# A change to a kernel

A Trainium2 kernel in raw Bass. Each change is traced through the code before it is run; then its result is given, and at the end why.

## The inputs

From the reference program:

~~~python
kernel_name = 'mk_cond_resid_d1_seqx_r2_4bcdfd'
_drawn_inputs = setup_inputs
def setup_inputs(seed: int=0):
    np.random.seed(seed)
    _w = jnp.asarray
    def _rec_inputs():
        import jax
        import jax.numpy as jnp
        _rk = jax.random.key(seed)
        x = 4.136e-05 + 0.9999 * jax.random.normal(jax.random.fold_in(_rk, 1), (32, 512, 512), jnp.float32)
        _lenS = 512 - jax.random.randint(jax.random.fold_in(_rk, 7), (32,), 0, max(1, 512 // 4) + 1, jnp.int32)
        _lenS2 = 512 - jax.random.randint(jax.random.fold_in(_rk, 8), (32,), 0, max(1, 512 // 4) + 1, jnp.int32)
        cond_1024 = -0.00608245 + 1.00131 * jax.random.normal(jax.random.fold_in(_rk, 11), (32, 512), jnp.float32)
        return (x, cond_1024)
    x, cond_1024 = _rec_inputs()
    def _L0_cond_setup():
        import jax, jax.numpy as jnp
        import numpy as np
        B, T, D_IN, V_IN, E = (64, 128, 512, 512, 512)
        key = jax.random.key(seed)
        ks = jax.random.split(key, 16)
        s = 0.01
        return {'video': jax.random.normal(ks[0], (B, V_IN), jnp.float32), 'seq': jax.random.normal(ks[1], (B, T, D_IN), jnp.float32), 'W_z': jax.random.normal(ks[2], (D_IN, E), jnp.float32) * s, 'U_z': jax.random.normal(ks[3], (E, E), jnp.float32) * s, 'C_z': jax.random.normal(ks[4], (V_IN, E), jnp.float32) * s, 'b_z': jnp.zeros((E,), jnp.float32), 'W_r': jax.random.normal(ks[5], (D_IN, E), jnp.float32) * s, 'U_r': jax.random.normal(ks[6], (E, E), jnp.float32) * s, 'C_r': jax.random.normal(ks[7], (V_IN, E), jnp.float32) * s, 'b_r': jnp.zeros((E,), jnp.float32), 'W': jax.random.normal(ks[8], (D_IN, E), jnp.float32) * s, 'U': jax.random.normal(ks[9], (E, E), jnp.float32) * s, 'C': jax.random.normal(ks[10], (V_IN, E), jnp.float32) * s, 'b': jnp.zeros((E,), jnp.float32)}
    _L0_cond_all = _L0_cond_setup()
    _L0_cond_in = {k: v for k, v in _L0_cond_all.items() if k in ('W_z', 'U_z', 'C_z', 'b_z', 'W_r', 'U_r', 'C_r', 'b_r', 'W', 'U', 'C', 'b')}
    del _L0_cond_all
    return {'x': x, 'cond_1024': cond_1024, 'L0_cond_W_z': _L0_cond_in['W_z'], 'L0_cond_U_z': _L0_cond_in['U_z'], 'L0_cond_C_z': _L0_cond_in['C_z'], 'L0_cond_b_z': _L0_cond_in['b_z'], 'L0_cond_W_r': _L0_cond_in['W_r'], 'L0_cond_U_r': _L0_cond_in['U_r'], 'L0_cond_C_r': _L0_cond_in['C_r'], 'L0_cond_b_r': _L0_cond_in['b_r'], 'L0_cond_W': _L0_cond_in['W'], 'L0_cond_U': _L0_cond_in['U'], 'L0_cond_C': _L0_cond_in['C'], 'L0_cond_b': _L0_cond_in['b']}
def setup_inputs(seed=0):
    import zlib
    import numpy as np
    out = dict(_drawn_inputs(seed))
    spreads = {'L0_cond_b_z': (0.0, 0.8), 'L0_cond_b_r': (0.0, 0.8), 'L0_cond_b': (0.0, 0.1)}
    factors = {'L0_cond_W_z': 3.823,
     'L0_cond_U_z': 8.0,
     'L0_cond_C_z': 4.656,
     'L0_cond_W_r': 8.0,
     'L0_cond_U_r': 8.0,
     'L0_cond_C_r': 8.0}
    for name, (base, spread) in spreads.items():
        noise = np.random.default_rng([zlib.crc32(name.encode()), seed]).standard_normal(out[name].shape)
        drawn = base * np.exp(spread * noise) if base else spread * noise
        out[name] = jnp.asarray(drawn.astype(out[name].dtype))
    for name, factor in factors.items():
        out[name] = (out[name] * factor).astype(out[name].dtype)
    return out
~~~

## The kernel

This version passes the check below.

~~~python
import concourse.bass as bass
from concourse import mybir
from contextlib import ExitStack
def conditioned_gru_residual_kernel(nc, x, cond, W_z, U_z, C_z, b_z, W_r, U_r, C_r, b_r, W_h, U_h, C_h, b_h, out):
    f32, f16, bf16, i32 = mybir.dt.float32, mybir.dt.float16, mybir.dt.bfloat16, mybir.dt.int32
    ALU, ACT, AX = mybir.AluOpType, mybir.ActivationFunctionType, mybir.AxisListType
    B, T, D = x.shape
    E = U_z.shape[1]
    P = 128
    J = P // B
    Q = P // B
    N = E // J
    G = 3
    R, Z, C = 0, 1, 2
    BANK = 512
    SET = 4
    BLOCK = 8
    BODY = 8
    BUFS = 4
    OUTS = 2
    STEPS = BLOCK * BODY
    PASSES = T // STEPS
    SLOTS = 4
    HALVES = 2
    PARTS = ((0, 0), (0, 1), (1, 0))
    GROUPS = Q * len(PARTS)
    BEFORE_C = 3
    PE_SLOT, DVE_SLOT = 0, 8
    BY_QUEUE = {nc.sync.engine: (0, 2), nc.scalar.engine: (1, 3)}
    POW = 14
    LEAST = 2.0 ** -60
    SETS = T // SET
    TOTAL_STEP, POWER_STEP, DOWN_STEP = 0, 1, 2
    SUM_STEP, WHOLE_STEP, HIGH_STEP, TURN_AHEAD = 0, 1, 2, 3
    UZ, UR = G, G + 1
    SPLITS = (R, Z, C, UR, UZ)
    GATES = 2
    W_GATES, W_C, U_GATES = 0, 1, 2
    SCALES = ((R, Z), (C,), (UZ, UR))
    SCALE_OF = {g: k for k, group in enumerate(SCALES) for g in group}
    assert D == E and J * N == E and Q * B == N and T % STEPS == 0
    x_rows = x.rearrange("b (n t) (j e) -> n j b t e", t=BLOCK, j=J)
    out_rows = out.rearrange("b (n t) (j e) -> n j b t e", t=BLOCK, j=J)
    ctx = ExitStack()
    with ctx:
        def sb(name, shape, dt=f32):
            return ctx.enter_context(nc.sbuf_tensor(name, shape, dt))
        def sem(name):
            return ctx.enter_context(nc.semaphore(name))
        u = sb("u", [P, G, Q, E])
        w_stage = sb("w_stage", [P, G, Q, E])
        w = [sb(n, [P, G, Q, E], f16) for n in ("w_hi", "w_lo")]
        uz = [sb(n, [P, Q, E], f16) for n in ("uz_hi", "uz_lo")]
        ur = [sb(n, [P, Q, E], f16) for n in ("ur_hi", "ur_lo")]
        h_hi, h_lo = sb("h_hi", [P, N], f16), sb("h_lo", [P, N], f16)
        gates_up, gates_down, gates_minus = sb("gates_up", [P, 1]), sb("gates_down", [P, 1]), sb("gates_minus", [P, 1])
        c_w = sb("c_w", [P, G, Q, E])
        x_nat = [sb(f"x_nat{n}", [P, BLOCK, N]) for n in range(BUFS)]
        result = [sb(f"result{n}", [P, BLOCK, N]) for n in range(OUTS)]
        x_abs = sb("x_abs", [P, SET * N], bf16)
        x_sum = sb("x_sum", [P, 3])
        x_pow, x_up, x_down = ([sb(f"{n}{k}", [P, c]) for k in range(2)] for n, c in (("x_pow", 1), ("x_up", 1), ("x_down", 2)))
        x_whole = [sb(f"x_whole{k}", [P, SET * N]) for k in range(2)]
        table = sb("table", [P, 1])
        x_parts = [sb(f"x_parts{k}", [P, SET * N, 2], f16) for k in range(2)]
        x_t = sb("x_t", [P, SET, N, 2], f16)
        row_sum, all_sum = sb("row_sum", [P, B]), sb("all_sum", [P, B])
        w_top = sb("w_top", [P, len(SPLITS)])
        w_pow, w_up, w_down = (sb(n, [P, len(SCALES)]) for n in ("w_pow", "w_up", "w_down"))
        state = sb("state", [P, SLOTS, N])
        h_t = sb("h_t", [P, N])
        reset = sb("reset", [P, N])
        reset_t = sb("reset_t", [P, N])
        gate_r, gate_z, gate_c = sb("gate_r", [P, N]), sb("gate_z", [P, N]), sb("gate_c", [P, N])
        keep, kept, taken = sb("keep", [P, N]), sb("kept", [P, N]), sb("taken", [P, N])
        cond_nat = sb("cond_nat", [P, N])
        cond_t = sb("cond_t", [P, N])
        bias = sb("bias", [P, G, N])
        base = sb("base", [P, G, N])
        zeros = sb("zeros", [P, BANK], f16)
        banks = [ctx.enter_context(nc.psum_tensor(f"banks{k}", [P, GATES, BANK], f32)) for k in range(2)]
        c_bank = ctx.enter_context(nc.psum_tensor("c_bank", [P, HALVES, BANK], f32))
        p_bank = [ctx.enter_context(nc.psum_tensor(f"p_bank{k}", [P, BANK], f32)) for k in range(2)]
        def cell(k, g):
            return banks[k][:, g, 0:N]
        s_state_zero, s_zeros = sem("s_state_zero"), sem("s_zeros")
        s_cond_in, s_bias_in = sem("s_cond_in"), sem("s_bias_in")
        s_c_in, s_w_in, s_u_in = ([sem(f"{n}{g}") for g in range(G)] for n in ("s_c_in", "s_w_in", "s_u_in"))
        s_cond_t, s_base_mm, s_base, s_bits = sem("s_cond_t"), sem("s_base_mm"), sem("s_base"), sem("s_bits")
        x_in = [sem(f"x_in{n}") for n in range(BUFS)]
        result_out = [sem(f"result_out{n}") for n in range(OUTS)]
        s_row_sum, s_all_sum = sem("s_row_sum"), sem("s_all_sum")
        s_w_top, s_w_total, s_w_link, s_w_up, s_w_hi, s_w_lo = (
            sem(n) for n in ("s_w_top", "s_w_total", "s_w_link", "s_w_up", "s_w_hi", "s_w_lo"))
        h_hi_ready, h_lo_ready, s_gates_scale = sem("h_hi_ready"), sem("h_lo_ready"), sem("s_gates_scale")
        x_whole_ready, x_down_ready = sem("x_whole_ready"), sem("x_down_ready")
        x_summed, x_totaled, x_link, x_scaled = sem("x_summed"), sem("x_totaled"), sem("x_link"), sem("x_scaled")
        x_hi_ready, x_lo_ready, x_t_ready = sem("x_hi_ready"), sem("x_lo_ready"), sem("x_t_ready")
        seeded, c_seeded, projected = sem("seeded"), sem("c_seeded"), sem("projected")
        r_mm, z_mm, c_mm = sem("r_mm"), sem("z_mm"), sem("c_mm")
        r_gate, z_keep, z_gate, c_gate = sem("r_gate"), sem("z_keep"), sem("z_gate"), sem("c_gate")
        reset_ready, reset_t_ready = sem("reset_ready"), sem("reset_t_ready")
        kept_ready, taken_ready = sem("kept_ready"), sem("taken_ready")
        h_ready, h_t_ready, out_ready = sem("h_ready"), sem("h_t_ready"), sem("out_ready")
        def stage_of(g):
            return u[:, Z] if g == UZ else u[:, R] if g == UR else w_stage[:, g]
        def split_of(g, part_):
            return uz[part_][:] if g == UZ else ur[part_][:] if g == UR else w[part_][:, g]
        def half(a):
            return slice(N // HALVES * a, N // HALVES * (a + 1))
        def base_cell(g):
            return c_bank[:, 0, 0:N] if g == C else cell(1, g)
        def half_cols(j, a):
            return slice(N * j + N // HALVES * a, N * j + N // HALVES * (a + 1))
        def in_halves(tile):
            return tile.rearrange("p (a n) -> p a n", a=HALVES)
        def part(j):
            return slice(B * j, B * (j + 1))
        def cols(c):
            return slice(N * c, N * (c + 1))
        def load_weights(queue, tile, source, done):
            rows = source.rearrange("(j q s) e -> j s q e", j=J, q=Q)
            for p in BY_QUEUE[queue.engine]:
                queue.dma_start(tile[part(p)], rows[p]).then_inc(done, 16)
        block = ctx.enter_context(nc.Block())
        @block.sync
        def _(sp):
            def load_x(n, j):
                for p in range(J):
                    sp.dma_start(x_nat[j][part(p)], x_rows[n, p]).then_inc(x_in[j], 16)
            load_weights(sp, w_stage[:, R], W_r, s_w_in[R])
            load_weights(sp, w_stage[:, Z], W_z, s_w_in[Z])
            load_x(0, 0)
            load_weights(sp, w_stage[:, C], W_h, s_w_in[C])
            sp.dma_start(cond_nat[:], cond.rearrange("b (j e) -> j b e", j=J)).then_inc(s_cond_in, 16)
            load_weights(sp, u[:, Z], U_z, s_u_in[Z])
            load_weights(sp, u[:, R], U_r, s_u_in[R])
            for g, b in enumerate((b_r, b_z, b_h)):
                sp.dma_start(bias[:, g], b.rearrange("(j e) -> j e", j=J).unsqueeze(1).to_broadcast([J, B, N])).then_inc(s_bias_in, 16)
            for g, c in enumerate((C_r, C_z, C_h)):
                load_weights(sp, c_w[:, g], c, s_c_in[g])
            load_weights(sp, u[:, C], U_h, s_u_in[C])
            for n in range(1, BUFS):
                load_x(n, n)
            def block_of_steps(i, j, last):
                n = i * BODY + j
                if last and j == BODY - 1:
                    sp.wait_ge(out_ready, T - 1)
                    for p in range(J):
                        sp.dma_start(out_rows[n, p][:, 0:BLOCK - 1], result[j % OUTS][part(p), 0:BLOCK - 1])\
                            .then_inc(result_out[j % OUTS], 16)
                    sp.wait_ge(out_ready, T)
                    sp.dma_start(out_rows[n][:, :, BLOCK - 1], result[j % OUTS][:, BLOCK - 1]).then_inc(result_out[j % OUTS], 16)
                    return
                sp.wait_ge(out_ready, BLOCK * (n + 1) if last else sp.snap(BLOCK * n + BLOCK))
                if not (last and j >= BODY - BUFS):
                    load_x(n + BUFS, j % BUFS)
                for p in range(J):
                    sp.dma_start(out_rows[n, p], result[j % OUTS][part(p)]).then_inc(result_out[j % OUTS], 16)
            with nc.Fori(0, PASSES - 1, engines=[sp.engine], hint_back_edge=True) as i:
                for j in range(BODY):
                    block_of_steps(i, j, False)
            for j in range(BODY):
                block_of_steps(PASSES - 1, j, True)
            for n in range(OUTS):
                sp.wait_ge(result_out[n], 16 * J * (T // BLOCK // OUTS) + (16 if n == OUTS - 1 else 0))
        @block.gpsimd
        def _(pool):
            nc.gpsimd.memset(state[:], 0.0).then_inc(s_state_zero, 1)
            nc.gpsimd.memset(h_t[:], 0.0).then_inc(s_state_zero, 1)
            nc.gpsimd.memset(zeros[:], 0.0).then_inc(s_zeros, 1)
            nc.gpsimd.memset(all_sum[:], 1.0).then_inc(s_all_sum, 1)
            nc.gpsimd.memset(row_sum[:], 0.0).then_inc(s_row_sum, 1)
            for p in range(J):
                pool.wait_ge(s_row_sum, p + 1)
                nc.gpsimd.affine_select(out=row_sum[:], in_=row_sum[:], compare_op=ALU.not_equal, fill=1.0, base=-B * p,
                                        pattern=[[-1, B]], channel_multiplier=1).then_inc(s_row_sum, 1)
            pool.wait_ge(s_state_zero, 2)
            pool.sem_inc(h_t_ready, HALVES)
            def rest_of_x(k, part_of):
                return nc.gpsimd.tensor_tensor(x_parts[k][:, part_of, 1], x_whole[k][:, part_of], x_parts[k][:, part_of, 0],
                                               ALU.subtract)
            pool.wait_ge(x_hi_ready, 1)
            rest_of_x(0, slice(0, SET * N)).then_inc(x_lo_ready, SET)
            def step(i, tt, first, last):
                s = i * STEPS + tt
                j, t = divmod(tt, BLOCK)
                m, c = tt // SET + 1, tt % SET
                now = s + 1 if first or last else pool.snap(s + 1)
                pool.wait_ge(z_keep, now)
                nc.gpsimd.tensor_tensor(kept[:], keep[:], state[:, (tt - 1) % SLOTS], ALU.mult).then_inc(kept_ready, 1)
                if not (last and m == STEPS // SET):
                    if c == 0:
                        sets = i * (STEPS // SET) + (m + 1)
                        pool.wait_ge(x_hi_ready, sets if first or last else pool.snap(sets))
                    rest_of_x(m % 2, cols(c)).then_inc(x_lo_ready, 1)
                o = j % OUTS
                if t == 0 and (j >= OUTS or not first):
                    pool.wait_ge(result_out[o], 16 * J * (i * (BODY // OUTS) + j // OUTS))
                pool.wait_ge(h_ready, HALVES * (s + 1) if first or last else pool.snap(HALVES * s + HALVES))
                if not (last and tt == STEPS - 1):
                    pool.wait_ge(h_lo_ready, HALVES * (s + 2) if first or last else pool.snap(HALVES * s + 2 * HALVES))
                nc.gpsimd.tensor_tensor(result[o][:, t], x_nat[j % BUFS][:, t], state[:, tt % SLOTS], ALU.add)\
                    .then_inc(out_ready, 1)
            for tt in range(STEPS):
                step(0, tt, True, False)
            with nc.Fori(1, PASSES - 1, engines=[pool.engine], hint_back_edge=True) as i:
                for tt in range(STEPS):
                    step(i, tt, False, False)
            for tt in range(STEPS):
                step(PASSES - 1, tt, False, True)
        @block.tensor
        def _(pe):
            def product(out, turned, weights, first=False, halves=None):
                for q in range(Q):
                    if halves is not None and q % (Q // HALVES) == 0:
                        pe.wait_ge(*halves[q * HALVES // Q])
                    for j in range(J):
                        last = nc.tensor.matmul(out[part(j)], turned[:, part(q)], weights[:, q, cols(j)],
                                                start=first and q == 0, stop=q == Q - 1, skip_group_check=True)
                return last
            def candidate_product(halves):
                for h in range(HALVES):
                    pe.wait_ge(*halves[h])
                    qs = range(Q // HALVES * h, Q // HALVES * (h + 1))
                    order = [(q, a) for a in range(HALVES) for q in qs] if h else [(q, a) for q in qs for a in range(HALVES)]
                    for q, a in order:
                        for j in range(J):
                            last = nc.tensor.matmul(c_bank[part(j), a, 0:N // HALVES], reset_t[:, part(q)],
                                                    u[:, C, q, half_cols(j, a)], start=False, stop=q == Q - 1,
                                                    skip_group_check=True)
                        if q == Q - 1:
                            last.then_inc(c_mm, 1)
            def project(k, c, g0, g1):
                for f in range(g0, g1):
                    q, (a, b) = f // len(PARTS), PARTS[f % len(PARTS)]
                    for j in range(J):
                        last = nc.tensor.matmul(p_bank[k][part(j), 0:G * N], x_t[:, c, part(q), a],
                                                w[b][:, :, q, cols(j)], start=f == 0, stop=f == GROUPS - 1,
                                                skip_group_check=True)
                    if f == GROUPS - 1:
                        last.then_inc(projected, 1)
            def total(out, ones, of):
                for n, column in enumerate(of):
                    for j in range(J):
                        last = nc.tensor.matmul(out[part(j)], ones[:], column, start=n == 0, stop=n == len(of) - 1,
                                                skip_group_check=True)
                return last
            def clear_bits(cells):
                nc.tensor.matmul(cells, zeros[:, 0:P], zeros[:, 0:N], start=True, stop=True).then_inc(s_bits, 1)
            def total_x(k, c, of, sets):
                pe.wait_ge(x_summed, sets)
                total(p_bank[k][:, G * N + c:G * N + c + 1], row_sum, [x_sum[:, of:of + 1]]).then_inc(x_totaled, 1)
            def reset_product(out, halves):
                passes = [(h, a, b) for h in range(HALVES) for a in range(2) for b in range(2 - a)]
                for n, (h, a, b) in enumerate(passes):
                    if b == 0:
                        pe.wait_ge((h_hi_ready, h_lo_ready)[a], halves[h])
                    for q in range(Q // HALVES * h, Q // HALVES * (h + 1)):
                        for j in range(J):
                            last = nc.tensor.matmul(out[part(j)], (h_hi, h_lo)[a][:, part(q)], ur[b][:, q, cols(j)],
                                                    start=False, stop=n == len(passes) - 1 and q == Q - 1,
                                                    skip_group_check=True)
                return last
            def update_product(out):
                for a, b in PARTS:
                    for q in range(Q):
                        for j in range(J):
                            last = nc.tensor.matmul(out[part(j)], (h_hi, h_lo)[a][:, part(q)], uz[b][:, q, cols(j)],
                                                    start=False, stop=q == Q - 1, skip_group_check=True)
                return last
            def total_w(k):
                pe.wait_ge(s_w_top, sum(len(group) for group in SCALES[:k + 1]))
                total(banks[0][:, Z, k:k + 1], all_sum, [w_top[:, g:g + 1] for g in SCALES[k]]).then_inc(s_w_total, 1)
            pe.wait_ge(s_all_sum, 1)
            total_w(W_GATES)
            pe.wait_ge(s_w_up, W_GATES + 1)
            total_w(W_C)
            pe.wait_ge(s_row_sum, J + 1)
            for m in range(2):
                total_x(1, m, 1 + m, m + 1)
            pe.wait_ge(s_w_up, W_C + 1)
            total_w(U_GATES)
            pe.wait_ge(s_cond_t, 1)
            for g in range(G):
                pe.wait_ge(s_c_in[g], 16 * Q)
                product(base_cell(g), cond_t, c_w[:, g], first=True).then_inc(s_base_mm, 1)
            pe.wait_ge(s_w_up, U_GATES + 1)
            pe.wait_ge(s_zeros, 1)
            for g in range(GATES):
                clear_bits(cell(0, g))
            clear_bits(c_bank[:, 1, 0:N])
            pe.wait_ge(s_w_hi, G)
            pe.wait_ge(s_w_lo, G)
            for s in range(2):
                pe.wait_ge(x_t_ready, s + 1)
                project(s, s, 0, GROUPS)
            pe.wait_ge(seeded, 1)
            pe.sem_inc(r_mm, 1)
            pe.sem_inc(z_mm, 1)
            pe.wait_ge(c_seeded, 1)
            pe.sem_inc(c_mm, HALVES)
            pe.wait_ge(x_t_ready, 3)
            total_x(TOTAL_STEP % 2, 0, 0, 3)
            project(0, 2, 0, GROUPS)
            pe.wait_ge(s_w_hi, len(SPLITS))
            pe.wait_ge(s_w_lo, len(SPLITS))
            pe.wait_ge(s_u_in[C], 16 * Q)
            def step(m, tt):
                s = m * SET + tt
                c, k = tt % SET, tt % 2
                now = pe.snap(s + 1)
                halves = [pe.snap(HALVES * s + (a + 1)) for a in range(HALVES)]
                pe.wait_ge(seeded, now)
                reset_product(cell(k, R), halves).then_inc(r_mm, 1)
                update_product(cell(k, Z)).then_inc(z_mm, 1)
                pe.wait_ge(c_seeded, now)
                if c == TOTAL_STEP:
                    total_x(TOTAL_STEP % 2, 0, 0, pe.snap(m + (tt // SET + 3)))
                pe.wait_ge(x_t_ready, pe.snap(s + 3))
                project(k, (c + 2) % SET, 0, BEFORE_C)
                candidate_product([(reset_t_ready, a) for a in halves])
                project(k, (c + 2) % SET, BEFORE_C, GROUPS)
            with nc.Fori(0, SETS, engines=[pe.engine], hint_back_edge=True, head_slot={pe.engine: PE_SLOT}) as m:
                for tt in range(1, SET + 1):
                    step(m, tt)
        @block.scalar
        def _(act):
            def set_of(m):
                return x_nat[m // 2 % BUFS][:, m % 2 * SET:(m % 2 + 1) * SET]
            def sum_x(m, c):
                nc.scalar.activation(x_abs[:], set_of(m), ACT.Abs, accum_out=x_sum[:, c:c + 1]).then_inc(x_summed, 1)
            def whole_x(m):
                nc.scalar.activation(x_whole[m % 2][:], set_of(m), ACT.Copy, scale=x_up[m % 2][:]).then_inc(x_whole_ready, 1)
            def high_x(m):
                nc.scalar.activation(x_parts[m % 2][:, :, 0], set_of(m), ACT.Copy, scale=x_up[m % 2][:])\
                    .then_inc(x_hi_ready, 1)
            load_weights(act, w_stage[:, R], W_r, s_w_in[R])
            load_weights(act, w_stage[:, Z], W_z, s_w_in[Z])
            load_weights(act, w_stage[:, C], W_h, s_w_in[C])
            load_weights(act, u[:, Z], U_z, s_u_in[Z])
            load_weights(act, u[:, R], U_r, s_u_in[R])
            act.wait_ge(x_in[0], 16 * J)
            sum_x(0, 1)
            act.wait_ge(x_summed, 1)
            sum_x(1, 2)
            for g, c in enumerate((C_r, C_z, C_h)):
                load_weights(act, c_w[:, g], c, s_c_in[g])
            load_weights(act, u[:, C], U_h, s_u_in[C])
            def high_w(g):
                k = SCALE_OF[g]
                act.wait_ge(s_w_up, k + 1)
                nc.scalar.activation(split_of(g, 0), stage_of(g), ACT.Copy, scale=w_up[:, k:k + 1]).then_inc(s_w_hi, 1)
            high_w(R)
            high_w(Z)
            for m in range(2):
                act.wait_ge(x_scaled, m + 1)
                whole_x(m)
                high_x(m)
            high_w(C)
            high_w(UR)
            high_w(UZ)
            nc.scalar.activation(table[:], w_up[:, 0:1], ACT.Sigmoid)
            act.wait_ge(s_gates_scale, 1)
            def step(i, tt, last, first=False):
                s = i * STEPS + tt
                k = tt % 2
                now = s + 1 if first or last else act.snap(s + 1)
                for a in range(HALVES):
                    act.wait_ge(h_t_ready, HALVES * s + (a + 1) if first or last else act.snap(HALVES * s + (a + 1)))
                    nc.scalar.activation(h_hi[:, half(a)], h_t[:, half(a)], ACT.Copy, scale=2.0 ** POW)\
                        .then_inc(h_hi_ready, 1)
                act.wait_ge(r_mm, now)
                for a in range(HALVES):
                    nc.scalar.activation(gate_r[:, half(a)], banks[k][:, R, half(a)], ACT.Sigmoid, scale=gates_down[:])\
                        .then_inc(r_gate, 1)
                act.wait_ge(z_mm, now)
                nc.scalar.activation(keep[:], cell(k, Z), ACT.Sigmoid, scale=gates_minus[:]).then_inc(z_keep, 1)
                nc.scalar.activation(gate_z[:], cell(k, Z), ACT.Sigmoid, scale=gates_down[:]).then_inc(z_gate, 1)
                if last and tt == STEPS - 1:
                    act.sem_inc(h_hi_ready, HALVES)
                for a in range(HALVES):
                    act.wait_ge(c_mm, HALVES * s + (a + 1) if first or last else act.snap(HALVES * s + (a + 1)))
                    nc.scalar.activation(gate_c[:, half(a)], c_bank[:, a, 0:N // HALVES], ACT.Tanh).then_inc(c_gate, 1)
                def count(v):
                    return v if first or last else act.snap(v)
                def more(sets):
                    return not (last and tt // SET + sets >= STEPS // SET)
                m, t = divmod(tt, SET)
                now_m = i * (STEPS // SET) + m
                if first and tt == 0:
                    act.wait_ge(x_in[1], 16 * J)
                    act.wait_ge(x_summed, 2)
                    sum_x(2, 0)
                if t == SUM_STEP and not more(3):
                    act.sem_inc(x_summed, 1)
                if t == SUM_STEP and more(3):
                    act.wait_ge(x_totaled, count(now_m + 3))
                    if (m + 3) % 2 == 0:
                        b, u_ = divmod((m + 3) // 2, BUFS)
                        act.wait_ge(x_in[u_], count(16 * J * (i * (BODY // BUFS) + b + 1)))
                    sum_x(m + 3, 0)
                if t == WHOLE_STEP and more(2):
                    act.wait_ge(x_scaled, count(now_m + 3))
                    act.wait_ge(x_lo_ready, count(SET * now_m + SET))
                    whole_x(m + 2)
                if t == HIGH_STEP and more(2):
                    act.wait_ge(x_t_ready, count(SET * now_m + SET))
                    high_x(m + 2)
            for tt in range(SET):
                step(0, tt, False, True)
            with nc.Fori(0, PASSES - 1, engines=[act.engine], hint_back_edge=True) as i:
                nc.scalar.activation(table[:], gates_minus[:], ACT.Sigmoid)
                for tt in range(SET, STEPS + SET):
                    step(i, tt, False)
            for tt in range(SET, STEPS):
                step(PASSES - 1, tt, True)
        @block.vector
        def _(dve):
            V = nc.vector
            links = [0]
            def link(op):
                op.then_inc(s_w_link, 1)
                links[0] += 1
                dve.wait_ge(s_w_link, links[0])
            def up_of(out, power, pow_=POW):
                return V.tensor_scalar(out.bitcast(i32), power.bitcast(i32), -1.0, float((254 + pow_) << 23),
                                       ALU.mult, ALU.add)
            def exponent_of(out, power):
                return V.tensor_scalar(out.bitcast(i32), power.bitcast(i32), 0x7F800000, None, ALU.bitwise_and)
            def power_x(k, total, m, count):
                dve.wait_ge(x_totaled, count(m + 1))
                exponent_of(x_pow[k][:], total).then_inc(x_link, 1)
            def least_x(k, m, count):
                dve.wait_ge(x_link, count(2 * m + 1))
                V.tensor_scalar(x_pow[k][:], x_pow[k][:], LEAST, None, ALU.max).then_inc(x_link, 1)
            def up_x(k, m, count):
                dve.wait_ge(x_link, count(2 * m + 2))
                up_of(x_up[k][:], x_pow[k][:]).then_inc(x_scaled, 1)
            def scale_down(k):
                V.tensor_scalar(x_down[k][:], w_down[:, 0:2], x_pow[k][:], None, ALU.mult).then_inc(x_down_ready, 1)
            def turn_x(k, c, sets):
                dve.wait_ge(x_lo_ready, sets)
                V.transpose(x_t[:, c].rearrange("p n a -> p (n a)").bitcast(i32),
                            x_parts[k][:, cols(c)].rearrange("p n a -> p (n a)").bitcast(i32)).then_inc(x_t_ready, 1)
            def seed_gates(k, d):
                V.scalar_tensor_tensor(banks[k][:, :, 0:N], p_bank[k][:, 0:GATES * N].rearrange("p (g n) -> p g n", g=GATES),
                                       x_down[d][:, W_GATES:W_GATES + 1], base[:, 0:GATES], ALU.mult, ALU.add)\
                    .then_inc(seeded, 1)
            def seed_c(k, d):
                V.scalar_tensor_tensor(c_bank[:, :, 0:N // HALVES], in_halves(p_bank[k][:, cols(C)]),
                                       x_down[d][:, W_C:W_C + 1], in_halves(base[:, C]), ALU.mult, ALU.add)\
                    .then_inc(c_seeded, 1)
            def top_of_w(g):
                dve.wait_ge((s_u_in[Z] if g == UZ else s_u_in[R] if g == UR else s_w_in[g]), 16 * J)
                V.tensor_reduce(w_top[:, g:g + 1], stage_of(g), AX.XY, ALU.max, apply_absolute_value=True)\
                    .then_inc(s_w_top, 1)
            def scale_of_w(k):
                dve.wait_ge(s_w_total, k + 1)
                power = w_pow[:, k:k + 1]
                link(V.tensor_copy(power, banks[0][:, Z, k:k + 1]))
                link(exponent_of(power, power))
                link(V.tensor_scalar(power, power, LEAST, None, ALU.max))
                up_of(w_up[:, k:k + 1], power).then_inc(s_w_up, 1)
                link(V.tensor_scalar(w_down[:, k:k + 1], power, 2.0 ** (-2 * POW), None, ALU.mult))
            def rest_of_w(m):
                g = SPLITS[m]
                k = SCALE_OF[g]
                dve.wait_ge(s_w_hi, m + 1)
                flat = [t.rearrange("p q e -> p (q e)") for t in (split_of(g, 1), stage_of(g), split_of(g, 0))]
                V.scalar_tensor_tensor(flat[0], flat[1], w_up[:, k:k + 1], flat[2], ALU.mult, ALU.subtract)\
                    .then_inc(s_w_lo, 1)
            def scales_of_gates():
                link(V.tensor_copy(gates_down[:], w_down[:, U_GATES:U_GATES + 1]))
                link(V.tensor_scalar(gates_minus[:], gates_down[:], -1.0, None, ALU.mult))
                dve.sem_inc(s_gates_scale, 1)
                link(up_of(gates_up[:], w_pow[:, U_GATES:U_GATES + 1], 2 * POW))
                link(V.tensor_scalar(w_down[:, W_GATES:W_GATES + 1], w_down[:, W_GATES:W_GATES + 1], gates_up[:], None,
                                     ALU.mult))
                dve.wait_ge(s_bias_in, 16 * G)
                link(V.tensor_scalar(bias[:, 0:GATES], bias[:, 0:GATES], gates_up[:], None, ALU.mult))
            def bases():
                dve.wait_ge(s_base_mm, GATES)
                V.scalar_tensor_tensor(base[:, 0:GATES], banks[1][:, :, 0:N], gates_up[:], bias[:, 0:GATES], ALU.mult, ALU.add)\
                    .then_inc(s_base, 1)
                dve.wait_ge(s_base_mm, G)
                V.tensor_tensor(base[:, C], base_cell(C), bias[:, C], ALU.add).then_inc(s_base, 1)
            top_of_w(R)
            top_of_w(Z)
            scale_of_w(W_GATES)
            top_of_w(C)
            dve.wait_ge(s_cond_in, 16)
            V.transpose(cond_t[:], cond_nat[:]).then_inc(s_cond_t, 1)
            scale_of_w(W_C)
            dve.wait_ge(x_totaled, 2)
            for m in range(2):
                power_x(m, p_bank[1][:, G * N + m:G * N + m + 1], m, int)
                least_x(m, m, int)
                up_x(m, m, int)
            top_of_w(UZ)
            top_of_w(UR)
            rest_of_w(0)
            scale_of_w(U_GATES)
            rest_of_w(1)
            for c in range(TURN_AHEAD):
                turn_x(0, c, SET)
            rest_of_w(2)
            scales_of_gates()
            scale_down(0)
            bases()
            rest_of_w(3)
            dve.wait_ge(s_base, 2)
            dve.wait_ge(x_down_ready, 1)
            dve.wait_ge(projected, 1)
            seed_gates(0, 0)
            dve.wait_ge(s_bits, GATES + 1)
            def begin(i, tt, last):
                s = i * STEPS + tt
                m, t = divmod(tt, SET)
                now_m = i * (STEPS // SET) + m
                def count(v):
                    return v if last else dve.snap(v)
                now = count(s + 1)
                def more(sets):
                    return not (last and m + sets >= STEPS // SET)
                for a in range(HALVES):
                    dve.wait_ge(h_hi_ready, count(HALVES * s + (a + 1)))
                    V.scalar_tensor_tensor(h_lo[:, half(a)], h_t[:, half(a)], 2.0 ** POW, h_hi[:, half(a)], ALU.mult,
                                           ALU.subtract).then_inc(h_lo_ready, 1)
                seed_c(tt % 2, m % 2)
                if t == POWER_STEP and more(2):
                    dve.wait_ge(projected, count(s + 2))
                    power_x(m % 2, p_bank[TOTAL_STEP % 2][:, G * N:G * N + 1], now_m + 2, count)
                if t == DOWN_STEP and more(1):
                    scale_down((m + 1) % 2)
            def go_on(i, tt, last):
                s = i * STEPS + tt
                m, t = divmod(tt, SET)
                now_m = i * (STEPS // SET) + m
                old, new = state[:, (tt - 1) % SLOTS], state[:, tt % SLOTS]
                def count(v):
                    return v if last else dve.snap(v)
                now = count(s + 1)
                def more(sets):
                    return not (last and m + sets >= STEPS // SET)
                for a in range(HALVES):
                    ready = count(HALVES * s + (a + 1))
                    dve.wait_ge(r_gate, ready)
                    V.tensor_tensor(reset[:, half(a)], gate_r[:, half(a)], old[:, half(a)], ALU.mult).then_inc(reset_ready, 1)
                    dve.wait_ge(reset_ready, ready)
                    V.transpose(reset_t[:, half(a)], reset[:, half(a)]).then_inc(reset_t_ready, 1)
                if t == POWER_STEP and more(2):
                    least_x(m % 2, now_m + 2, count)
                if not (last and tt == STEPS - 1):
                    if t == SET - 1:
                        dve.wait_ge(x_down_ready, count(now_m + 2))
                    dve.wait_ge(projected, count(s + 2))
                    seed_gates((tt + 1) % 2, (tt + 1) // SET % 2)
                if t == POWER_STEP and more(2):
                    up_x(m % 2, now_m + 2, count)
                dve.wait_ge(kept_ready, now)
                if last and tt >= STEPS - TURN_AHEAD:
                    dve.sem_inc(x_t_ready, 1)
                else:
                    ahead_m, c = divmod(tt + TURN_AHEAD, SET)
                    turn_x(ahead_m % 2, c, count(s + (TURN_AHEAD + 1)))
                ready = [count(HALVES * s + (a + 1)) for a in range(HALVES)]
                def take(a):
                    dve.wait_ge(c_gate, ready[a])
                    V.tensor_tensor(taken[:, half(a)], gate_c[:, half(a)], gate_z[:, half(a)], ALU.mult).then_inc(taken_ready, 1)
                def renew(a):
                    dve.wait_ge(taken_ready, ready[a])
                    V.tensor_tensor(new[:, half(a)], taken[:, half(a)], kept[:, half(a)], ALU.add).then_inc(h_ready, 1)
                def turn(a):
                    dve.wait_ge(h_ready, ready[a])
                    V.transpose(h_t[:, half(a)], new[:, half(a)]).then_inc(h_t_ready, 1)
                take(0)
                renew(0)
                take(1)
                turn(0)
                if last and tt == STEPS - 1:
                    dve.sem_inc(seeded, 1)
                    dve.sem_inc(c_seeded, 1)
                    dve.sem_inc(h_lo_ready, HALVES)
                    dve.sem_inc(reset_t_ready, HALVES)
                renew(1)
                turn(1)
            begin(0, 0, True)
            rest_of_w(4)
            with nc.Fori(0, PASSES - 1, engines=[dve.engine], hint_back_edge=True, head_slot={dve.engine: DVE_SLOT}) as i:
                for tt in range(STEPS):
                    go_on(i, tt, False)
                    begin(i, tt + 1, False)
            for tt in range(STEPS):
                go_on(PASSES - 1, tt, True)
                if tt < STEPS - 1:
                    begin(PASSES - 1, tt + 1, True)
_INS = ["x", "cond_1024", "L0_cond_W_z", "L0_cond_U_z", "L0_cond_C_z", "L0_cond_b_z", "L0_cond_W_r", "L0_cond_U_r",
        "L0_cond_C_r", "L0_cond_b_r", "L0_cond_W", "L0_cond_U", "L0_cond_C", "L0_cond_b"]
def kernel(**inputs):
    import numpy as _np
    import concourse.bacc as _bacc
    from concourse import mybir as _mybir
    from concourse.bass_utils import run_bass_kernel_spmd as _run
    nc = _bacc.Bacc("TRN2", target_bir_lowering=False, num_devices=1)
    arrays, args = {}, []
    for name in _INS:
        a = _np.ascontiguousarray(inputs[name])
        arrays[f"in_{name}_dram"] = a
        args.append(nc.dram_tensor(f"in_{name}_dram", a.shape, _mybir.dt.from_np(a.dtype), kind="ExternalInput").ap())
    shape = inputs["x"].shape
    args.append(nc.dram_tensor("out_dram", shape, _mybir.dt.float32, kind="ExternalOutput").ap())
    conditioned_gru_residual_kernel(nc, *args)
    r = _run(nc, [arrays], core_ids=[0])
    return r.results[0]["out_dram"]
~~~

## The check

Each version is built for the chip and then run in the instruction-level simulator with its race detector on. The run must end, and the outputs must be finite and agree with the reference within bounds. A version can fail by a data race, a semaphore race, a deadlock, NaN or inf, wrong values, a read of memory that it has not written, or a refusal by the build. The simulator fills memory that was never written with NaN and refuses most reads of bytes that still belong to an earlier tile.

## Change 1, to the kernel above

~~~diff
--- before.py
+++ after.py
@@ -240,17 +240,17 @@
                                                 skip_group_check=True)
                     if f == GROUPS - 1:
                         last.then_inc(projected, 1)
-            def total(out, ones, of):
+            def total(out, ones, of, first=True):
                 for n, column in enumerate(of):
                     for j in range(J):
-                        last = nc.tensor.matmul(out[part(j)], ones[:], column, start=n == 0, stop=n == len(of) - 1,
+                        last = nc.tensor.matmul(out[part(j)], ones[:], column, start=first and n == 0, stop=n == len(of) - 1,
                                                 skip_group_check=True)
                 return last
             def clear_bits(cells):
                 nc.tensor.matmul(cells, zeros[:, 0:P], zeros[:, 0:N], start=True, stop=True).then_inc(s_bits, 1)
-            def total_x(k, c, of, sets):
+            def total_x(k, c, of, sets, first=True):
                 pe.wait_ge(x_summed, sets)
-                total(p_bank[k][:, G * N + c:G * N + c + 1], row_sum, [x_sum[:, of:of + 1]]).then_inc(x_totaled, 1)
+                total(p_bank[k][:, G * N + c:G * N + c + 1], row_sum, [x_sum[:, of:of + 1]], first).then_inc(x_totaled, 1)
             def reset_product(out, halves):
                 passes = [(h, a, b) for h in range(HALVES) for a in range(2) for b in range(2 - a)]
                 for n, (h, a, b) in enumerate(passes):
@@ -315,11 +315,11 @@
                 reset_product(cell(k, R), halves).then_inc(r_mm, 1)
                 update_product(cell(k, Z)).then_inc(z_mm, 1)
                 pe.wait_ge(c_seeded, now)
-                if c == TOTAL_STEP:
-                    total_x(TOTAL_STEP % 2, 0, 0, pe.snap(m + (tt // SET + 3)))
                 pe.wait_ge(x_t_ready, pe.snap(s + 3))
                 project(k, (c + 2) % SET, 0, BEFORE_C)
                 candidate_product([(reset_t_ready, a) for a in halves])
+                if c == TOTAL_STEP:
+                    total_x(TOTAL_STEP % 2, 0, 0, pe.snap(m + (tt // SET + 3)), False)
                 project(k, (c + 2) % SET, BEFORE_C, GROUPS)
             with nc.Fori(0, SETS, engines=[pe.engine], hint_back_edge=True, head_slot={pe.engine: PE_SLOT}) as m:
                 for tt in range(1, SET + 1):
~~~

### Trace

1. The hunks, in order.
 - `total` gains `first=True`; its start flag becomes `first and n == 0`.
 - `total_x` gains `first=True` and passes it on. This touches column G*N + c (384 for c=0, 385 for c=1) of `p_bank[k]`, `x_sum`, `x_summed` and `x_totaled`.
 - In PE `step`, the `c == TOTAL_STEP` call moves from before `project(k, ..., 0, BEFORE_C)` to after `candidate_product`, with `False`. It touches `p_bank[0]`.

2. Defaults. B=32, J=4, Q=4, N=128, SETS=128. `total_w` calls `total(..., of)` without `first`, and the prologue `total_x` calls also omit it, so they still start. Operands are unchanged: `row_sum` [128,32] and `x_sum` [128,1], into 32 partitions of one PSUM bank. Nothing new in legality or space.

3. Does the unstarted total add onto an old sum? At s=4, k=0. `project(0, 2, 0, 3)` issues f=0 with `start=f == 0` for j=0..3, so each quadrant of `p_bank[0]` gets a starting matmul on columns 0:384. The Trainium skill's PSUM page says a start clears the bits of the whole 2 KiB bank in the written quadrants, leaving data. Column 384 is therefore clear in all four quadrants. f=1 and f=2 write only columns 0:384, and `candidate_product` writes `c_bank`. The four total matmuls, one per quadrant, find clear bits and overwrite. With `of` of one column there is no second addition.

4. Does the total harm the open projection? Its start is false, so the partial sums' bits in 0:384 stay set, and f=3..11 have start false and add. Column 384 is outside their output. `stop=True` in mid-group has no effect by the same page, and `skip_group_check=True` is given. A start here would have wiped the projection's bits; `False` is what prevents it.

5. Is the total read in time and before it is overwritten? `projected` is 3 after the prologue and s+3 after step s. In `begin` at s=5, DVE waits `projected` 7, which step 4 ends with, and `power_x` waits `x_totaled` 4. The prologue gives 3 and s=4 gives the fourth. The next write to `p_bank[0]` is in step 6, after `c_seeded` 7, which DVE raises in `begin` of 6, behind the read. Step 6's start keeps the data anyway.
 Earlier readers: `seed_gates` and `seed_c` for step 4 precede `seeded` 5 and `c_seeded` 5, both waited before step 4's project. No concurrent reader remains.

6. Can the later `x_totaled` deadlock? At s=4 PE waits `x_summed` 4: `sum_x(3, 0)` ran in ACT step 0. ACT step 4 does its gates and `Tanh` first, needing `c_mm` from the candidate product, now before the total, and only then waits `x_totaled` 4. `candidate_product` needs `reset_t_ready`, from DVE `go_on` after `r_gate`; neither waits on that total. ACT, DVE and PE form no cycle.
 A middle set M: PE waits `x_summed` M+3, made by ACT at set M-1; ACT at set M waits `x_totaled` M+3, made by PE at s=4M. `x_sum` column 0 is rewritten by `sum_x(M+3)` only after that wait.

7. The tail. `m` = 127 gives s=512 and a wait of `x_summed` 131. Sums number 128 and the `not more(3)` branch adds three, at sets 125, 126, 127: 131. `candidate_product` at s=512 is released by `dve.sem_inc(reset_t_ready, HALVES)`, so the total still runs.
 New looseness: at s=500 ACT may do `act.sem_inc(x_summed, 1)` (to 129) once `c_mm` comes, before PE's wait for 128. Can 129 stand in for an unfinished sum? `sum_x(127, 0)` is in ACT step 496; ACT is strict FIFO, and ACT's later gates feed DVE and PE before `c_mm` of 500 arrives, so 128 was reached first. The increments stay ordered among themselves, and no later `sum_x` writes `x_sum`. An increment ordered after those that a `>=` wait counts takes nothing from it by running ahead.

8. `project` of f≥3 still sits behind the `x_summed` wait, satisfied a set earlier. The `pe.snap` expression is the same.

9. Weighing: the riskiest access is the unstarted write of column 384 between two halves of a projection. It closes on `start=f == 0` having cleared the bank in all quadrants, and on `first and n == 0` keeping the bits. The small remainder is the tail's looser `x_summed`, ordered by ACT's queue and the step chain. The forecast is a pass.

Verdict before the run: it passes the check (chance of passing: 88 in 100).

### Result

The version passed the check. It also gave the right result on a Trainium2 chip.

## Why change 1 passed

A near version failed with a data race:

~~~text
PsumBankConflict: PSUM bank conflict (core 0): DVE READ(p_bank1) and the earlier PE WRITE(p_bank1) both use PSUM bank 7, partitions 0-31, and nothing orders them: the earlier instruction is PE instruction #176 and engine DVE is only synchronized with PE instructions through #175.
Prior Instruction I-2496 :  PE Matmult wait:S[x_summed]>=3 out=[dt.float32@p_bank1_set+384:[[512, 32], [1, 1]]] in=[dt.float32@x_sum_set:[[3, 128], [1, 1]], dt.float32@row_sum_set:[[32, 128], [1, 32]]] start_tensor_calc=True stop_tensor_calc=True tile_size=(128, 32) tile_position=(0, 0) 
[cut]
~~~

From that version to this one:

~~~diff
--- before.py
+++ after.py
@@ -32,5 +32,4 @@
     SETS = T // SET
     TOTAL_STEP, POWER_STEP, DOWN_STEP = 0, 1, 2
-    TOTAL_BANK = (TOTAL_STEP + 1) % 2
     SUM_STEP, WHOLE_STEP, HIGH_STEP, TURN_AHEAD = 0, 1, 2, 3
     UZ, UR = G, G + 1
@@ -242,15 +241,15 @@
                     if f == GROUPS - 1:
                         last.then_inc(projected, 1)
-            def total(out, ones, of):
+            def total(out, ones, of, first=True):
                 for n, column in enumerate(of):
                     for j in range(J):
-                        last = nc.tensor.matmul(out[part(j)], ones[:], column, start=n == 0, stop=n == len(of) - 1,
+                        last = nc.tensor.matmul(out[part(j)], ones[:], column, start=first and n == 0, stop=n == len(of) - 1,
                                                 skip_group_check=True)
                 return last
             def clear_bits(cells):
                 nc.tensor.matmul(cells, zeros[:, 0:P], zeros[:, 0:N], start=True, stop=True).then_inc(s_bits, 1)
-            def total_x(k, c, of, sets):
+            def total_x(k, c, of, sets, first=True):
                 pe.wait_ge(x_summed, sets)
-                total(p_bank[k][:, G * N + c:G * N + c + 1], row_sum, [x_sum[:, of:of + 1]]).then_inc(x_totaled, 1)
+                total(p_bank[k][:, G * N + c:G * N + c + 1], row_sum, [x_sum[:, of:of + 1]], first).then_inc(x_totaled, 1)
             def reset_product(out, halves):
                 passes = [(h, a, b) for h in range(HALVES) for a in range(2) for b in range(2 - a)]
@@ -303,5 +302,5 @@
             pe.sem_inc(c_mm, HALVES)
             pe.wait_ge(x_t_ready, 3)
-            total_x(TOTAL_BANK, 0, 0, 3)
+            total_x(TOTAL_STEP % 2, 0, 0, 3)
             project(0, 2, 0, GROUPS)
             pe.wait_ge(s_w_hi, len(SPLITS))
@@ -321,5 +320,5 @@
                 candidate_product([(reset_t_ready, a) for a in halves])
                 if c == TOTAL_STEP:
-                    total_x(TOTAL_BANK, 0, 0, pe.snap(m + (tt // SET + 3)))
+                    total_x(TOTAL_STEP % 2, 0, 0, pe.snap(m + (tt // SET + 3)), False)
                 project(k, (c + 2) % SET, BEFORE_C, GROUPS)
             with nc.Fori(0, SETS, engines=[pe.engine], hint_back_edge=True, head_slot={pe.engine: PE_SLOT}) as m:
@@ -532,5 +531,5 @@
                 if t == POWER_STEP and more(2):
                     dve.wait_ge(projected, count(s + 2))
-                    power_x(m % 2, p_bank[TOTAL_BANK][:, G * N:G * N + 1], now_m + 2, count)
+                    power_x(m % 2, p_bank[TOTAL_STEP % 2][:, G * N:G * N + 1], now_m + 2, count)
                 if t == DOWN_STEP and more(1):
                     scale_down((m + 1) % 2)
~~~

The easiest place to break is the total's write to column 384 of `p_bank[0]`, between f=2 and f=3 of the projection filling the same bank.

By the skill's PSUM page, a start clears the whole bank's bits in the written quadrants. `start=f == 0` thus leaves column 384 clear, and the unstarted total overwrites it. `start=first and n == 0`, called with `False`, keeps the projection's partial sums accumulating; a start there would have wiped their bits.

Sharing the projection's bank also orders the readers. At s=4, DVE's next reads of `p_bank[0]` wait for `projected` 7, raised after the total. Earlier readers finish before `c_seeded` 5.

The near version put totals in `p_bank[1]` through `TOTAL_BANK`. Its message names the prologue total (`x_summed` >= 3, `start_tensor_calc=True`), which follows `project(1, 1, 0, GROUPS)`. The DVE read is likely `seed_gates` for step 1, waiting only for `projected` 2, which fits "through #175" while the total is #176. By the code, the loop total there has the same gap at s=4: `seed_gates` for step 5 waits only for `projected` 6. That pair was not run to a report.

Here the prologue total also writes `p_bank[0]`, after `c_seeded` 1 and before `projected` 3. The bank conflict rule stands in both the message and the PSUM page.

The trace in hindsight. The forecast was right. Steps 3 to 5 decided it: cleared bits at column 384, no second start inside the open group, and readers of `p_bank[0]` gated by `projected` 7 and `c_seeded` 5. Recounted: `x_totaled` is 3 after the prologue and 4 at s=4; `x_summed` ends at 128 sums plus 3, which is 131, matching the wait at m=127. The pass settles, for the run, the no-cycle argument of step 6 and the looser tail of step 7. No step rested on left-out lines.

To carry over. When a small matmul result is moved into a bank that a projection is filling, check that its start flag does not clear the open group's bits, that the earlier readers of that bank finish before a semaphore value that PE waits for ahead of the small matmul, and that every later reader waits on a semaphore raised after it; another bank may have readers released earlier.
